# A change to a kernel

A Trainium2 kernel in raw Bass. Each change is traced through the code before it is run; then its result is given, and at the end why.

## The inputs

From the reference program:

~~~python
kernel_name = 'mk_decoder_postln_d2_seqx_r4_6bc367'
~~~

The reference program's inputs, by name, type and shape:

~~~text
x: float32 [4, 512, 256]
ctx_1024: float32 [4, 1024, 256]
L0_attn_norm_w: float32 [256]
L0_attn_Wq: float32 [256, 1024]
L0_attn_Wkv: float32 [256, 2048]
L0_attn_Wo: float32 [1024, 256]
L0_attn_q_gamma: float32 [16, 64]
L0_attn_k_gamma: float32 [16, 64]
L0_xattn_x1: float32 [1024, 256]
L0_xattn_W1: float32 [256, 256]
L0_xattn_b1: float32 [256]
L0_xattn_W2: float32 [256, 256]
L0_xattn_b2: float32 [256]
L0_xattn_W3: float32 [256, 256]
L0_xattn_b3: float32 [256]
L0_ffn_router_w: float32 [256, 8]
L0_ffn_w1: float32 [8, 256, 1024]
L0_ffn_b1: float32 [8, 1024]
L0_ffn_w2: float32 [8, 1024, 256]
L0_ffn_b2: float32 [8, 256]
L0_ffn_gamma: float32 [8, 256]
L0_ffn_beta: float32 [8, 256]
L1_attn_Wq: float32 [256, 256]
L1_attn_Wk: float32 [256, 256]
L1_attn_Wv: float32 [256, 256]
L1_attn_Wc: float32 [256, 256]
L1_attn_terrace_mix: float32 [64]
L1_attn_index_decays: float32 [16, 64]
L1_attn_mega_decays: float32 [16]
L1_xattn_ln_gamma: float32 [256]
L1_xattn_ln_beta: float32 [256]
L1_xattn_w_q: float32 [256, 1024]
L1_xattn_w_kv: float32 [256, 2048]
L1_xattn_w_out: float32 [1024, 256]
L1_xattn_b_out: float32 [256]
L1_xattn_gate: float32 [1]
L1_ffn_rW1: float32 [256, 512]
L1_ffn_rb1: float32 [512]
L1_ffn_rW2: float32 [512, 4]
L1_ffn_rb2: float32 [4]
L1_ffn_We1: float32 [4, 256, 1024]
L1_ffn_be1: float32 [4, 1024]
L1_ffn_We2: float32 [4, 1024, 256]
L1_ffn_be2: float32 [4, 256]
~~~

## The kernel

This version passes the check below. Parts that the changes do not touch are left out, as marked.

~~~python
import itertools
from contextlib import ExitStack
import concourse.bass as bass
from concourse import mybir
F32 = mybir.dt.float32
F32R = mybir.dt.float32r
BF16 = mybir.dt.bfloat16
ALU = mybir.AluOpType
ACT = mybir.ActivationFunctionType
AX = mybir.AxisListType
P = 128
B = 4
L = 512
D = 256
TC = L // P
KC = D // P
SC = 1024
LN_EPS = 1e-5
SLOTS = 23 * 256
ds = bass.ds
# ... lines 21 to 23 left out
def setup(nc, g, ctx, x):
    g.X = ctx.enter_context(nc.sbuf_tensor("X", [P, B * TC, D], F32))
    g.ident = ctx.enter_context(nc.sbuf_tensor("ident", [P, P], F32))
    g.ones = ctx.enter_context(nc.sbuf_tensor("ones", [P, 64], F32))
    g.neg_half = ctx.enter_context(nc.sbuf_tensor("neg_half", [P, 16], F32))
    g.bank = ctx.enter_context(nc.psum_tensor("bank", [P, 8, 512], F32))
# ... lines 30 to 54 left out
class Norm:
    def __init__(self, nc, c, name, t=None):
# ... lines 57 to 61 left out
        self.sum_ready = nc.alloc_semaphore(f"{name}_sum_ready")
# ... lines 63 to 66 left out
        self.banks_free = nc.alloc_semaphore(f"{name}_banks_free")
# ... lines 68 to 88 left out
def l0_attention(nc, g, x, norm_w, wq, wkv, wo, q_gamma_t, k_gamma_t):
# ... lines 90 to 94 left out
    HI, LO = 0, 1
    RMS_EPS = 1.1920929e-07
    X, ident, bank = g.X, g.ident, g.bank
    with ExitStack() as c:
        def sb(name, shape, dt=F32):
            return c.enter_context(nc.sbuf_tensor("a0_" + name, shape, dt))
        def sem(name):
            return nc.alloc_semaphore("a0_" + name)
# ... lines 103 to 113 left out
        xs = sb("xs", [P, TC, D])
        XS = sb("x_split", [P, 2, 2, KC, L], F32R)
# ... lines 116 to 123 left out
        E = sb("E", [P, ER, 2, L])
# ... lines 125 to 127 left out
        oT = sb("oT", [P, NP, L])
        ln = Norm(nc, c, "a0_ln")
        w_raw = E[:, :, :, :].rearrange("p r h n -> p (r h n)")
        w_loaded = [sem("wq_loaded"), sem("wk_loaded"), sem("wv_loaded")]
        wo_loaded, gam_loaded, gam_ready, made = sem("wo_loaded"), sem("gam_loaded"), sem("gam_ready"), sem("made")
        w_high, w_low = sem("w_high"), sem("w_low")
        ssq_ready, ms_ready, rs_ready, xs_ready = sem("ssq_ready"), sem("ms_ready"), sem("rs_ready"), sem("xs_ready")
        xtp_ready, xs_high, xs_low = sem("xtp_ready"), sem("xs_high"), sem("xs_low")
# ... lines 136 to 140 left out
        s_ready, tanh_ready, e_ready, es_ready = sem("s_ready"), sem("tanh_ready"), sem("e_ready"), sem("es_ready")
        av_ready, avs_ready = sem("av_ready"), sem("avs_ready")
        den_ready, dn_ready, rec_ready, oT_ready = sem("den_ready"), sem("dn_ready"), sem("rec_ready"), sem("oT_ready")
        last_oT_ready, out_ready = sem("last_oT_ready"), sem("out_ready")
# ... lines 145 to 210 left out
        def _(act):
# ... lines 212 to 216 left out
            def row_squares(b):
# ... lines 218 to 220 left out
                for t in range(TC):
                    if t:
                        act.wait_ge(ssq_ready, b * TC + t)
                    act.activation(sq_junk[:, :], X[:, b * TC + t, :], ACT.Square,
                                   accum_out=ssq[:, t:t + 1]).then_inc(ssq_ready, 1)
# ... lines 226 to 229 left out
            def high_x(b, kc, at):
                act.wait_ge(xtp_ready, KC * b + kc + 1)
                act.activation(XS[:, b % 2, HI, kc, :], bank[:, at, :], ACT.Copy, scale=nw[:, kc:kc + 1]).then_inc(xs_high, 1)
# ... lines 233 to 249 left out
            def exps(q, k):
# ... lines 251 to 260 left out
                for h in range(2):
                    act.activation(E[:, m % ER, h, :], bank[:, 2 * (k % 2) + h, :], ACT.Tanh,
                                   scale=rn[:, q % 3, k, 1, h:h + 1]).then_inc(tanh_ready, 1)
# ... lines 264 to 306 left out
        def _(dve):
# ... lines 308 to 324 left out
            def low_x(b, kc, at):
                dve.wait_ge(xs_high, KC * b + kc + 1)
                dve.scalar_tensor_tensor(out=XS[:, b % 2, LO, kc, :], in0=bank[:, at, :], scalar=nw[:, kc:kc + 1],
                                         in1=XS[:, b % 2, HI, kc, :].bitcast(F32), op0=ALU.mult, op1=ALU.subtract).then_inc(xs_low, 1)
# ... lines 329 to 361 left out
            def normalise(q):
                b, p = divmod(q, NP)
                dve.wait_ge(rec_ready, TC * q + TC)
                dve.wait_ge(avs_ready, q + 1)
                if p == 0 and b >= 1:
                    dve.wait_ge(out_ready, TC * b)
                dve.tensor_tensor(oT[:, p, :], avs[:, q % 2, :], rec[:, :], ALU.mult).then_inc(oT_ready, 1)
            def normalise_last(n):
# ... lines 370 to 372 left out
                dve.tensor_tensor(oT[:, NP - 1, cols], avs[:, LAST % 2, cols], rec[:, cols], ALU.mult).then_inc(last_oT_ready, 1)
            def add_out(b, t, at):
                dve.wait_ge(out_ready, TC * b + t + 1)
                dve.tensor_tensor(ln.t[:, t, :], bank[:, at, 0:D], X[:, b * TC + t, :], ALU.add).then_inc(ln.sum_ready, 1)
# ... lines 377 to 379 left out
            for h in range(2):
                rows = slice(DH * h, DH * h + DH)
                dve.tensor_scalar(gam1[rows, :, :], gam[rows, :, :, h], 1.0, (DH / CLAMP) ** 0.5, ALU.add, ALU.mult).then_inc(gam_ready, 1)
            dve.wait_ge(gam_ready, 2)
            dve.tensor_tensor(gq[:, :], gam1[:, 0, :], gam1[:, 1, :], ALU.mult).then_inc(gam_ready, 1)
# ... lines 385 to 441 left out
        def _(pe):
# ... lines 443 to 446 left out
            def turn_x(b, kc, at):
                pe.wait_ge(xs_ready, b * TC + TC)
                wait_bank(at)
                for t in range(TC):
                    i = pe.transpose(bank[:, at, t * P:t * P + P], xs[:, t, kc * P:kc * P + P], ident[:, :])
                i.then_inc(xtp_ready, 1)
                taken[at] = ((xs_low, KC * b + kc + 1),)
            TERMS = ((HI, LO), (LO, HI), (HI, HI))
# ... lines 455 to 466 left out
            def values(b, half, t, at):
# ... lines 468 to 495 left out
            def scores(q, k):
# ... lines 497 to 501 left out
                for n, (i, j) in enumerate(TERMS):
                    for h in range(2):
                        rows = slice(DH * h, DH * h + DH)
                        m = pe.matmul(bank[:, 2 * (k % 2) + h, :], KS[rows, q % 3, i, k * P:k * P + P], QS[rows, q % 2, j, :],
                                      start=(n == 0), stop=(n == 2))
                m.then_inc(s_ready, 1)
                for h in range(2):
                    taken[2 * (k % 2) + h] = ((tanh_ready, 2 * (TC * q + k) + h + 1),)
            def weighted(q, s):
                b, p = divmod(q, NP)
# ... lines 512 to 514 left out
                for k in (2 * s, 2 * s + 1):
                    pe.wait_ge(e_ready, TC * q + k + 1)
                    for h in range(2):
                        m = pe.matmul(bank[DH * h:DH * h + DH, 6, :], V[:, k, p * P + DH * h:p * P + DH * h + DH],
                                      E[:, (TC * q + k) % ER, h, :], start=(k == 0), stop=(k == TC - 1))
                m.then_inc(av_ready, 1)
# ... lines 521 to 528 left out
            def project_out(b, t, at):
                if t == 0:
                    pe.wait_ge(wo_loaded, 16)
                    pe.wait_ge(oT_ready, NP * b + NP)
                wait_bank(at)
                for p in range(NP):
                    m = pe.matmul(bank[:, at, 0:D], oT[:, p, t * P:t * P + P], w_o[:, p, :], start=(p == 0), stop=(p == NP - 1))
                m.then_inc(out_ready, 1)
                taken[at] = ((ln.sum_ready, TC * b + t + 1),)
            def part_out(t, first, end):
# ... lines 539 to 543 left out
                else:
                    pe.wait_ge(oT_ready, NP * (B - 1) + end)
                for p in range(first, end):
                    m = pe.matmul(bank[:, at, 0:D], oT[:, p, t * P:t * P + P], w_o[:, p, :], start=(p == 0), stop=(p == NP - 1))
                if end == NP:
                    m.then_inc(out_ready, 1)
            for kc in range(KC):
                turn_x(0, kc, 4 + kc)
# ... lines 552 to 557 left out
            values(0, 0, 0, 0)
            values(0, 0, 1, 1)
            head_norms(1, 7)
            values(0, 0, 2, 2)
            values(0, 0, 3, 3)
            for q in range(GP):
                b, p = divmod(q, NP)
                scores(q, 0)
                scores(q, 1)
                if q >= 1:
                    weighted(q - 1, 1)
# ... lines 569 to 573 left out
                if p == 1 and b >= 1:
                    for t, at in OUT[0]:
                        project_out(b - 1, t, at)
                if q == LAST:
                    part_out(0, 0, NP - 2)
                if p == 2 and b + 1 < B:
                    turn_x(b + 1, 0, 7)
                scores(q, 2)
                scores(q, 3)
                weighted(q, 0)
                if q >= 1:
                    denominators(q - 1)
                if v_unit(b, p):
                    values(*v_unit(b, p), 4)
                if q + 2 < GP:
                    head_norms(q + 2, 5)
                if p == 1 and b >= 1:
                    for t, at in OUT[1]:
                        project_out(b - 1, t, at)
                if p == 2 and b + 1 < B:
                    turn_x(b + 1, 1, 7)
                if q == LAST:
                    part_out(1, 0, NP - 2)
            weighted(LAST, 1)
            denominators(LAST)
            for t in range(TC):
                part_out(t, NP - 2 if t < 2 else 0, NP - 1)
            for t in range(TC):
                part_out(t, NP - 1, NP)
# ... lines 603 to 608 stand in the diff
            return c.enter_context(nc.sbuf_tensor("c0_" + name, shape, dt))
        def sem(name):
            return nc.alloc_semaphore("c0_" + name)
# ... lines 612 to 814 stand in the diff
BLOCK = 256
BC = BLOCK // P
def most_blocks(experts):
    return (2 * B * L + experts * (BLOCK - 1)) // BLOCK
class Routing:
    def __init__(self, nc, c, name, experts):
        self.blocks = most_blocks(experts)
        self.weight = c.enter_context(nc.sbuf_tensor(f"{name}_weight", [P, 2, NT, 1], F32))
        self.slot = c.enter_context(nc.sbuf_tensor(f"{name}_slot", [P, 2, NT], mybir.dt.uint32))
        self.block_expert = c.enter_context(nc.sbuf_tensor(f"{name}_block_expert", [P, self.blocks], mybir.dt.int32))
class TopTwo:
    def __init__(self, nc, c, name):
        self.score = c.enter_context(nc.sbuf_tensor(f"{name}_score", [P, NT, 8], F32))
        self.top = c.enter_context(nc.sbuf_tensor(f"{name}_top", [P, NT, 8], F32))
        self.index = c.enter_context(nc.sbuf_tensor(f"{name}_index", [P, NT, 8], mybir.dt.uint32))
        self.index_f = c.enter_context(nc.sbuf_tensor(f"{name}_index_f", [P, NT, 2], F32))
        self.expert = c.enter_context(nc.sbuf_tensor(f"{name}_expert", [P, 8], mybir.dt.int32))
        self.expert_f = c.enter_context(nc.sbuf_tensor(f"{name}_expert_f", [P, 8], F32))
        self.pick = c.enter_context(nc.sbuf_tensor(f"{name}_pick", [P, 2, NT, 8], F32))
# ... lines 834 to 840 left out
    def maxima(self, dve, tiles):
        for n in tiles:
            dve.max(self.top[:, n, :], self.score[:, n, :]).then_inc(self.top_ready, 1)
# ... lines 844 to 847 left out
    def picks(self, dve):
# ... lines 849 to 853 left out
        for k in range(2):
            dve.tensor_tensor(self.pick[:, k, :, :], self.expert_f[:, None, :].to_broadcast([P, NT, 8]),
                              self.index_f[:, :, k:k + 1].to_broadcast([P, NT, 8]), ALU.is_equal).then_inc(self.pick_ready, 1)
class Slots:
    def __init__(self, nc, c, name, experts, routing):
        def sb(n, shape, dt=F32):
            return c.enter_context(nc.sbuf_tensor(f"{name}_{n}", shape, dt))
# ... lines 861 to 863 left out
        self.before = sb("before", [P, P])
# ... lines 865 to 896 left out
    def assign(self, g, dve, top):
# ... lines 898 to 905 left out
        step(dve.tensor_scalar(self.full[:, :], top.expert_f[:, :], float(BLOCK), None, ALU.mult))
# ... lines 907 to 909 left out
        before = g.bank[:, 3, 0:P].rearrange("p (n e) -> p n e", e=8)
# ... lines 911 to 913 left out
        step(dve.tensor_tensor(self.started[:, :, :], self.cum[:, NT, :, None].to_broadcast([P, 8, 8]),
                               self.full[:, None, :].to_broadcast([P, 8, 8]), ALU.is_gt))
# ... lines 916 to 931 left out
class TurnX:
    def __init__(self, nc, c, name, banks):
        self.banks = banks
        self.xTb = c.enter_context(nc.sbuf_tensor(f"{name}_xTb", [P, 2, KC, L], F32))
        self.turned = nc.alloc_semaphore(f"{name}_turned")
        self.xTb_ready = nc.alloc_semaphore(f"{name}_xTb_ready")
    def turn(self, g, pe, b):
        before = b - (1 if self.banks[0] == self.banks[1] else 2)
        if before >= 0:
            pe.wait_ge(self.xTb_ready, KC * (before + 1))
        for kc in range(KC):
            for t in range(TC):
                i = pe.transpose(g.bank[:, self.banks[b % 2] + kc, t * P:t * P + P], g.X[:, b * TC + t, kc * P:kc * P + P], g.ident[:, :])
            i.then_inc(self.turned, 1)
    def take(self, g, dve, b):
        for kc in range(KC):
            dve.wait_ge(self.turned, b * KC + kc + 1)
            dve.tensor_copy(self.xTb[:, b % 2, kc, :], g.bank[:, self.banks[b % 2] + kc, :]).then_inc(self.xTb_ready, 1)
def l0_router(nc, g, routing, router_w):
    E = 8
    with ExitStack() as c:
        def sb(name, shape, dt=F32):
            return c.enter_context(nc.sbuf_tensor("r0_" + name, shape, dt))
        def sem(name):
            return nc.alloc_semaphore("r0_" + name)
# ... lines 957 to 959 left out
        turn, top = TurnX(nc, c, "r0", (0, 4)), TopTwo(nc, c, "r0_top")
        slots = Slots(nc, c, "r0_slots", E, routing)
        w_loaded, logits_ready, logits_kept = sem("w_loaded"), sem("logits_ready"), sem("logits_kept")
# ... lines 963 to 965 left out
        def _(sp):
            sp.dma_start(w[:, :, :], router_w.rearrange("(k p) e -> p k e", p=P)).then_inc(w_loaded, 16)
            sp.wait_ge(w_loaded, 16)
# ... lines 969 to 973 left out
        def _(act):
            act.wait_ge(diff_ready, 1)
            act.activation(weight[:, 1, :, :], diff[:, :, :], ACT.Exp).then_inc(exp_ready, 1)
        @block.tensor
        def _(pe):
            def logits(b):
                if b == 0:
                    pe.wait_ge(w_loaded, 16)
                pe.wait_ge(turn.xTb_ready, b * KC + KC)
# ... lines 983 to 996 left out
        def _(dve):
            def keep_logits(b):
                dve.wait_ge(logits_ready, b + 1)
                dve.tensor_copy(top.score[:, b * TC:b * TC + TC, :],
                                g.bank[:, (2, 6)[b % 2], 0:TC * E].rearrange("p (t e) -> p t e", e=E)).then_inc(logits_kept, 1)
# ... lines 1002 to 1014 left out
            dve.tensor_tensor(diff[:, :, :], top.top[:, :, 1:2], top.top[:, :, 0:1], ALU.subtract).then_inc(diff_ready, 1)
# ... lines 1016 to 1018 left out
            dve.reciprocal(weight[:, 0, :, :], den[:, :, :]).then_inc(weight_ready, 1)
            dve.wait_ge(weight_ready, 2)
            dve.tensor_tensor(weight[:, 1, :, :], weight[:, 1, :, :], weight[:, 0, :, :], ALU.mult).then_inc(weight_ready, 1)
            dve.wait_ge(weight_ready, 3)
            slots.assign(g, dve, top)
def l1_router(nc, g, routing, rw1, rb1, rw2, rb2):
    E, RC = 4, 4
    with ExitStack() as c:
        def sb(name, shape, dt=F32):
            return c.enter_context(nc.sbuf_tensor("r1_" + name, shape, dt))
        def sem(name):
            return nc.alloc_semaphore("r1_" + name)
        w1 = sb("w1", [P, KC, RC * P])
        b1 = sb("b1", [P, RC])
        w2 = sb("w2", [P, RC, E])
# ... lines 1034 to 1036 left out
        mx, sub, ex = sb("mx", [P, NT]), sb("sub", [P, NT, E]), sb("ex", [P, NT, E])
        sums, rsum = sb("sums", [P, NT]), sb("rsum", [P, NT])
        turn, top = TurnX(nc, c, "r1", (0, 0)), TopTwo(nc, c, "r1_top")
        slots = Slots(nc, c, "r1_slots", E, routing)
        w_loaded, b_loaded, h_ready, rh_ready = sem("w_loaded"), sem("b_loaded"), sem("h_ready"), sem("rh_ready")
# ... lines 1042 to 1045 left out
        def _(sp):
            sp.dma_start(w1[:, :, :], rw1.rearrange("(k p) n -> p k n", p=P)).then_inc(w_loaded, 16)
            sp.dma_start(w2[:, :, :], rw2.rearrange("(k p) e -> p k e", p=P)).then_inc(w_loaded, 16)
            sp.dma_start(b1[:, :], rb1).then_inc(b_loaded, 16)
            sp.dma_start(b2row[:, :], rb2.partition_broadcast(P)).then_inc(b_loaded, 16)
            sp.wait_ge(w_loaded, 32)
# ... lines 1052 to 1130 left out
def experts(nc, g, name, E, routing, w1, b1, w2, b2, gamma=None, beta=None, eps=None, out=None):
    X, bank = g.X, g.bank
# ... lines 1133 to 1137 left out
    with ExitStack() as c:
        def sb(n, shape, dt=F32):
            return c.enter_context(nc.sbuf_tensor(f"{name}_{n}", shape, dt))
        def sem(n):
            return nc.alloc_semaphore(f"{name}_{n}")
# ... lines 1143 to 1148 left out
        xs = sb("xs", [P, 2, BC, D])
# ... lines 1150 to 1152 left out
        xb = sb("xb", [P, BC, D])
# ... lines 1154 to 1160 left out
        ln = Norm(nc, c, name + "_ln")
# ... lines 1162 to 1167 left out
        w1_loaded, w1h_ready, w1l_ready = sem("w1_loaded"), sem("w1h_ready"), sem("w1l_ready")
        turned, xTh_ready, xT_ready = sem("turned"), sem("xTh_ready"), sem("xT_ready")
        h_ready, hT_ready = sem("h_ready"), sem("hT_ready")
        out_ready, out_taken = sem("out_ready"), sem("out_taken")
        xb_ready, st_ready, mv_ready = sem("xb_ready"), sem("st_ready"), sem("mv_ready")
        ve_ready, rstd_ready, z_ready, o_ready = sem("ve_ready"), sem("rstd_ready"), sem("z_ready"), sem("o_ready")
# ... lines 1174 to 1259 left out
        def _(pe):
            def turn(pair, u):
                pe.wait_ge(x_loaded[u], pair * 16 + 16)
                for kc in range(KC):
                    for t in range(BC):
                        i = pe.transpose(bank[:, 2, kc * BLOCK + t * P:kc * BLOCK + t * P + P],
                                         xs[:, u, t, kc * P:kc * P + P], g.ident[:, :])
                i.then_inc(turned, 1)
# ... lines 1268 to 1405 left out
def l1_attention(nc, g, w_qkv_t, w_c_t, mix2, index_decays_t2, mega_decays):
# ... lines 1407 to 1415 left out
    X, ident, bank = g.X, g.ident, g.bank
    with ExitStack() as c:
        def sb(name, shape, dt=F32):
            return c.enter_context(nc.sbuf_tensor("t1_" + name, shape, dt))
        def sem(name):
            return nc.alloc_semaphore("t1_" + name)
# ... lines 1422 to 1433 left out
        xT = sb("xT", [P, KC, L])
# ... lines 1435 to 1442 left out
        VS = sb("VS", [P, 2, TC - 1, H, 32])
        E = sb("E", [P, 2, 4, L])
# ... lines 1445 to 1447 left out
        sums, rsum = sb("sums", [P, 2, 4]), sb("rsum", [P, 2, 4])
# ... lines 1449 to 1460 left out
        ln = Norm(nc, c, "t1_ln")
        parts = nc.dram_tensor("t1_parts", [B, 2, 2, 2, P, L], F32).ap()
        queries = nc.dram_tensor("t1_queries", [B, 2, P, L], F32).ap()
        w_loaded, wc_loaded, small_loaded = sem("w_loaded"), sem("wc_loaded"), sem("small_loaded")
# ... lines 1465 to 1467 left out
        xtp_ready, xT_ready = sem("xtp_ready"), sem("xT_ready")
# ... lines 1469 to 1475 left out
        s_ready, t_ready, t_half = sem("s_ready"), sem("t_ready"), sem("t_half")
        nmax_ready, nmax_t_ready = sem("nmax_ready"), sem("nmax_t_ready")
        e_ready, et_ready = sem("e_ready"), sem("et_ready")
        rsum_ready, R_ready = sem("rsum_ready"), sem("R_ready")
        ett_ready, EtT_ready = sem("ett_ready"), sem("EtT_ready")
        w_ready, av_ready = sem("w_ready"), sem("av_ready")
# ... lines 1482 to 1486 left out
        yt_ready, yT_ready, out_ready = sem("yt_ready"), sem("yT_ready"), sem("out_ready")
# ... lines 1488 to 1610 left out
            def exps(n, h):
                u, keys = 4 * n + h, (n % TC + 1) * P
                if h == 0 and n >= 2:
                    act.wait_ge(w_ready, n - 1)
                act.wait_ge(nmax_ready, u + 1)
                act.activation(E[:, n % 2, h, 0:keys], bank[:, u % 3, 0:keys], ACT.Exp,
                               bias=nmax[:, n % 2, h:h + 1], accum_out=sums[:, n % 2, h:h + 1]).then_inc(e_ready, 1)
# ... lines 1618 to 1717 left out
            def maxima(n, h):
                u, keys = 4 * n + h, (n % TC + 1) * P
                dve.wait_ge(s_ready, u + 1)
                dve.tensor_reduce(nmax[:, n % 2, h:h + 1], bank[:, u % 3, 0:keys], AX.X, ALU.max, negate=True).then_inc(nmax_ready, 1)
# ... lines 1722 to 1778 left out
            def add_out(b):
                for half in range(2):
                    dve.wait_ge(out_ready, 2 * b + half + 1)
                    for t in (2 * half, 2 * half + 1):
                        dve.tensor_tensor(ln.t[:, t, :], bank[:, 6 + half, D * (t % 2):D * (t % 2) + D], X[:, TC * b + t, :],
                                          ALU.add).then_inc(ln.sum_ready, 1)
# ... lines 1785 to 1821 left out
            def turn_x(b):
                for kc in range(KC):
                    wait_bank(6 + kc)
                    for t in range(TC):
                        i = pe.transpose(bank[:, 6 + kc, t * P:t * P + P], X[:, TC * b + t, kc * P:kc * P + P], ident[:, :])
                    i.then_inc(xtp_ready, 1)
                    taken[6 + kc] = ((xT_ready, KC * b + kc + 1),)
# ... lines 1829 to 1990 left out
    NS = SC // P
# ... lines 1992 to 1994 left out
    HI, LO = 0, 1
    X, ident, bank = g.X, g.ident, g.bank
    with ExitStack() as c:
        def sb(name, shape, dt=F32):
            return c.enter_context(nc.sbuf_tensor("c1_" + name, shape, dt))
        def sem(name):
            return nc.alloc_semaphore("c1_" + name)
# ... lines 2002 to 2008 left out
        XS = sb("x_split", [P, 2, KC, L], F32R)
        V = sb("V", [P, NS, INNER])
        E = sb("E", [P, ER, 2, L])
        oT = sb("oT", [P, NP, L])
# ... lines 2013 to 2015 left out
        nm = sb("nm", [P, TC, P])
# ... lines 2017 to 2024 left out
        ln = Norm(nc, c, "c1_ln")
        pre = Norm(nc, c, "c1_pre", ln.t)
        xn = ln.t
        small_loaded, wv_loaded, wo_loaded = sem("small_loaded"), sem("wv_loaded"), sem("wo_loaded")
        w_loaded, ctx_loaded = sem("w_loaded"), sem("ctx_loaded")
# ... lines 2030 to 2032 left out
        xtp_ready, xnT_ready, xs_high, xs_low = sem("xtp_ready"), sem("xnT_ready"), sem("xs_high"), sem("xs_low")
# ... lines 2034 to 2036 left out
        rough_ready, half_ready, nm_ready = sem("rough_ready"), sem("half_ready"), sem("nm_ready")
        mt_ready, MT_ready = sem("mt_ready"), sem("MT_ready")
        s_ready, e_ready, es_ready = sem("s_ready"), sem("e_ready"), sem("es_ready")
        av_ready, avs_ready = sem("av_ready"), sem("avs_ready")
        den_ready, dn_ready, rec_ready, oT_ready = sem("den_ready"), sem("dn_ready"), sem("rec_ready"), sem("oT_ready")
        xb_ready, out_ready = sem("xb_ready"), sem("out_ready")
# ... lines 2043 to 2142 left out
            def high_x(b, kc):
                act.wait_ge(xtp_ready, KC * b + kc + 1)
                if b >= 1:
                    act.wait_ge(xs_low, KC * (b - 1) + kc + 1)
                act.activation(xnT[:, kc, :], bank[:, 7, :], ACT.Identity, bias=gam_bet[:, 1, kc:kc + 1],
                               scale=gam_bet[:, 0, kc:kc + 1]).then_inc(xnT_ready, 1)
                act.wait_ge(xnT_ready, KC * b + kc + 1)
                act.activation(XS[:, HI, kc, :], xnT[:, kc, :], ACT.Copy).then_inc(xs_high, 1)
# ... lines 2151 to 2251 left out
            def low_x(b, kc):
                dve.wait_ge(xs_high, KC * b + kc + 1)
                dve.tensor_tensor(XS[:, LO, kc, :], xnT[:, kc, :], XS[:, HI, kc, :].bitcast(F32), ALU.subtract).then_inc(xs_low, 1)
# ... lines 2255 to 2266 left out
            def maxima(q, t):
                dve.wait_ge(half_ready, NS * q + 2 * t + 2)
                if q >= 1:
                    dve.wait_ge(mt_ready, 2 * (q - 1) + t // 2 + 1)
                dve.tensor_tensor(nm[:, t, 0:P:DH], half_max[:, 2 * t % 4, :], half_max[:, 2 * t % 4 + 1, :], ALU.min).then_inc(nm_ready, 1)
# ... lines 2272 to 2277 left out
            def normalise(q):
                b, p = divmod(q, NP)
                dve.wait_ge(rec_ready, 4 * q + 4)
                dve.wait_ge(avs_ready, q + 1)
                if p == 0 and b >= 1:
                    dve.wait_ge(out_ready, TC * b)
                dve.tensor_tensor(oT[:, p, :], avs[:, q % 2, :], rec[:, :], ALU.mult).then_inc(oT_ready, 1)
# ... lines 2285 to 2299 left out
            def add_out(b, t, at):
                dve.wait_ge(xb_ready, b + 1)
                dve.wait_ge(out_ready, TC * b + t + 1)
                dve.scalar_tensor_tensor(out=ln.t[:, t, :], in0=bank[:, at, 0:D], scalar=tg[:, 0:1], in1=ln.t[:, t, :],
                                         op0=ALU.mult, op1=ALU.add).then_inc(ln.sum_ready, 1)
# ... lines 2305 to 2389 left out
            def turn_x(b, kc):
                pe.wait_ge(pre.x_ready, b * TC + TC)
                wait_bank(7)
                for t in range(TC):
                    i = pe.transpose(bank[:, 7, t * P:t * P + P], xn[:, t, kc * P:kc * P + P], ident[:, :])
                i.then_inc(xtp_ready, 1)
                taken[7] = (xnT_ready, KC * b + kc + 1)
# ... lines 2397 to 2417 left out
            def values(b, half, s, at):
                wait_bank(at)
                for n, (kc, (i, j)) in enumerate(itertools.product(range(KC), TERMS)):
                    m = pe.matmul(bank[:, at, :], CS[:, i, kc, s * P:s * P + P], wv[:, j, kc, half * 512:half * 512 + 512],
                                  start=(n == 0), stop=(n == 5))
                m.then_inc(v_ready, 1)
                taken[at] = (V_ready, NS * (2 * b + half) + s + 1)
# ... lines 2425 to 2616 left out
~~~

## The check

Each version is built for the chip and then run in the instruction-level simulator with its race detector on. The run must end, and the outputs must be finite and agree with the reference within bounds. A version can fail by a data race, a semaphore race, a deadlock, NaN or inf, wrong values, a read of memory that it has not written, or a refusal by the build. The simulator fills memory that was never written with NaN and refuses most reads of bytes that still belong to an earlier tile. The race detector takes semaphore waits and drains, with what follows from them, as order. Queue order serves between TensorE's matmuls and transposes, except in the row-tile case below; on another engine it does not order a compute instruction's write after an earlier compute instruction's read, whatever the distance. It also counts as data races, when nothing orders them, two engines on one PSUM bank and 32-partition quadrant, reads included; two matmuls from different row tiles of one tiling mode into one bank and quadrant; and two Pool instructions in which different Q7 cores both read or both write the same 16 partitions, the cores being counted from each operand's start partition. A wait on an engine's compute instruction covers its earlier compute instructions. Most reads of SBUF or PSUM bytes last written under another tensor's name are refused, padding included.

## Change 1, to the kernel above

~~~diff
--- before.py
+++ after.py
@@ -603,6 +603,7 @@
 def l0_cross_attention(nc, g, ctx_rows, x1_t, w1_t, b1, w2_t, b2, w3_t, b3):
     SCALE = 8 ** -0.5
     NS = SC // P
+    NT0 = B * TC
     X, ident, bank = g.X, g.ident, g.bank
     with ExitStack() as c:
         def sb(name, shape, dt=F32):
@@ -612,203 +613,253 @@
         ctx = sb("ctx", [P, B * NS, D])
         x1T = sb("x1T", [P, KC, SC])
         w1, w2, w3 = sb("w1", [P, KC, D]), sb("w2", [P, KC, D]), sb("w3", [P, KC, D])
+        w2_rows = sb("w2_rows", [P, KC, D])
+        w23 = sb("w23", [P, KC, D])
         bias = sb("bias", [P, 2, KC])
-        b3row = sb("b3row", [P, D])
-        v1T = sb("v1T", [P, KC, SC])
-        xT = sb("xT", [P, KC, L])
-        xs = sb("xs", [P, TC, D])
-        xb = sb("xb", [P, TC, D])
-        mx, nm = sb("mx", [P, TC]), sb("nm", [P, TC])
-        sums, rsum = sb("sums", [P, TC]), sb("rsum", [P, TC])
+        b3row, b23row = sb("b3row", [P, D]), sb("b23row", [P, D])
+        VS = sb("VS", [P, 2, KC, SC], F32R)
+        XS = sb("XS", [P, 2, 2, KC, L], F32R)
+        xb = sb("xb", [P, 2, TC, D])
+        mx, nm = sb("mx", [P, 2 * TC]), sb("nm", [P, 2 * TC])
+        sums, rsum = sb("sums", [P, 2 * TC]), sb("rsum", [P, 2 * TC])
         E = sb("E", [P, 2, SC])
-        ET = sb("ET", [P, 2, NS, P])
-        v5 = sb("v5", [P, 2, D])
-        v5T = sb("v5T", [P, KC, L])
-        v6T = sb("v6T", [P, KC, L])
+        ET = sb("ET", [P, 2, NS, L])
+        oT = sb("oT", [P, KC, L])
         ln = Norm(nc, c, "c0_ln")
-        w_loaded, ctx_loaded, small_loaded = sem("w_loaded"), sem("ctx_loaded"), sem("small_loaded")
-        v1_ready, v1_kept = sem("v1_ready"), sem("v1_kept")
-        xs_ready = sem("xs_ready")
-        xtp_ready, xT_ready, xb_ready = sem("xtp_ready"), sem("xT_ready"), sem("xb_ready")
+        w1_loaded, w23_loaded, small_loaded = sem("w1_loaded"), sem("w23_loaded"), sem("small_loaded")
+        ctx_loaded = [sem(f"ctx_loaded_{b}") for b in range(B)]
+        v1_ready, v1_high, v1_low = sem("v1_ready"), sem("v1_high"), sem("v1_low")
+        w2t_ready, w2_kept, w23_ready, w23_kept, b23_ready = (sem("w2t_ready"), sem("w2_kept"), sem("w23_ready"), sem("w23_kept"),
+                                                               sem("b23_ready"))
+        xtp_ready, x_high, x_low, xb_ready = sem("xtp_ready"), sem("x_high"), sem("x_low"), sem("xb_ready")
         s_ready, mx_ready, nm_ready, e_ready = sem("s_ready"), sem("mx_ready"), sem("nm_ready"), sem("e_ready")
-        et_ready = sem("et_ready")
-        et0_kept, et1_kept = sem("et0_kept"), sem("et1_kept")
-        av_ready, rsum_ready, v5_ready = sem("av_ready"), sem("rsum_ready"), sem("v5_ready")
-        v5t_ready, v5T_ready = sem("v5t_ready"), sem("v5T_ready")
-        v6_ready, v6T_ready, v7_ready = sem("v6_ready"), sem("v6T_ready"), sem("v7_ready")
+        et_ready, et0_kept, et1_kept, rsum_ready = sem("et_ready"), sem("et0_kept"), sem("et1_kept"), sem("rsum_ready")
+        o_ready, oT_ready, out_ready = sem("o_ready"), sem("oT_ready"), sem("out_ready")
         block = c.enter_context(nc.Block())
+        HI, LO = 0, 1
         @block.sync
         def _(sp):
-            sp.dma_start(w1[:, :, :], w1_t.rearrange("(k p) n -> p k n", p=P)).then_inc(w_loaded, 16)
-            sp.dma_start(x1T[:, :, :], x1_t.rearrange("(k p) n -> p k n", p=P)).then_inc(w_loaded, 16)
-            sp.dma_start(w2[:, :, :], w2_t.rearrange("(k p) n -> p k n", p=P)).then_inc(w_loaded, 16)
-            sp.dma_start(w3[:, :, :], w3_t.rearrange("(k p) n -> p k n", p=P)).then_inc(w_loaded, 16)
-            sp.dma_start(ctx[:, :, :], ctx_rows.rearrange("b (k p) d -> p (b k) d", p=P)).then_inc(ctx_loaded, 16)
-            sp.wait_ge(w_loaded, 64)
-            sp.wait_ge(ctx_loaded, 16)
+            sp.dma_start(w1[:, :, :], w1_t.rearrange("(k p) n -> p k n", p=P)).then_inc(w1_loaded, 16)
+            sp.dma_start(x1T[:, :, :], x1_t.rearrange("(k p) n -> p k n", p=P)).then_inc(w1_loaded, 16)
+            sp.dma_start(w2[:, :, :], w2_t.rearrange("(k p) n -> p k n", p=P)).then_inc(w23_loaded, 16)
+            sp.dma_start(w3[:, :, :], w3_t.rearrange("(k p) n -> p k n", p=P)).then_inc(w23_loaded, 16)
+            for b in range(B):
+                sp.dma_start(ctx[:, b * NS:b * NS + NS, :], ctx_rows[b].rearrange("(k p) d -> p k d", p=P)).then_inc(ctx_loaded[b], 16)
+            for b in range(B):
+                sp.wait_ge(ctx_loaded[b], 16)
         @block.gpsimd
         def _(pool):
-            pool.wait_ge(small_loaded, 48)
-            with pool.Fori(0, B) as b:
+            pool.wait_ge(b23_ready, 1)
+            for b in range(B):
+                if b >= 2:
+                    pool.wait_ge(ln.sum_ready, TC * (b - 1))
                 for t in range(TC):
-                    pool.tensor_tensor(xb[:, t, :], X[:, b * TC + t, :], b3row[:, :], ALU.add).then_inc(xb_ready, 1)
+                    pool.tensor_tensor(xb[:, b % 2, t, :], X[:, b * TC + t, :], b23row[:, :], ALU.add).then_inc(xb_ready, 1)
                 ln.rstd(g, pool, b)
         @block.scalar
         def _(act):
             act.dma_start(bias[:, 0, :], b1).then_inc(small_loaded, 16)
             act.dma_start(bias[:, 1, :], b2).then_inc(small_loaded, 16)
             act.dma_start(b3row[:, :], b3.partition_broadcast(P)).then_inc(small_loaded, 16)
+            def high_x(b):
+                if b >= 2:
+                    act.wait_ge(s_ready, TC * (b - 1))
+                for kc in range(KC):
+                    act.wait_ge(xtp_ready, b * KC + kc + 1)
+                    act.activation(XS[:, b % 2, HI, kc, :], bank[:, 6 + kc, :], ACT.Copy).then_inc(x_high, 1)
+            def exps(n):
+                if n >= 2:
+                    act.wait_ge(et_ready, 2 * (n - 1))
+                act.wait_ge(nm_ready, n + 1)
+                m = slice(n % (2 * TC), n % (2 * TC) + 1)
+                s = bank[:, 2 * (n % 2):2 * (n % 2) + 2, :].rearrange("p a n -> p (a n)")
+                act.activation(E[:, n % 2, :], s, ACT.Exp, bias=nm[:, m], scale=SCALE, accum_out=sums[:, m]).then_inc(e_ready, 1)
+            def keep(n):
+                b, t = divmod(n, TC)
+                if b >= 2 and t == 0:
+                    act.wait_ge(o_ready, KC * (b - 1))
+                act.wait_ge(et_ready, 2 * n + 1)
+                act.activation(ET[:, b % 2, 0:4, t * P:t * P + P], bank[:, 4, :].rearrange("p (k n) -> p k n", k=4),
+                               ACT.Copy).then_inc(et0_kept, 1)
+            def keep_o(b):
+                if b >= 1:
+                    act.wait_ge(out_ready, TC * b)
+                for e in range(KC):
+                    act.wait_ge(o_ready, KC * b + e + 1)
+                    act.activation(oT[:, e, :], bank[:, 6 + e, :], ACT.Copy).then_inc(oT_ready, 1)
+            high_x(0)
             act.wait_ge(small_loaded, 48)
             for n in range(4):
                 e, s = n // 2, n % 2
                 act.wait_ge(v1_ready, n + 1)
-                act.activation(v1T[:, e, s * 512:s * 512 + 512], bank[:, n, :], ACT.Identity,
-                               bias=bias[:, 0, e:e + 1]).then_inc(v1_kept, 1)
-            with act.Fori(0, B) as b:
-                for kc in range(KC):
-                    act.wait_ge(xtp_ready, b * KC + kc + 1)
-                    act.activation(xT[:, kc, :], bank[:, 6 + kc, :], ACT.Copy).then_inc(xT_ready, 1)
-                def exps(t):
-                    if t >= 2:
-                        act.wait_ge(et_ready, b * 2 * TC + 2 * (t - 1))
-                    act.wait_ge(nm_ready, b * TC + t + 1)
-                    s = bank[:, 2 * (t % 2):2 * (t % 2) + 2, :].rearrange("p a n -> p (a n)")
-                    act.activation(E[:, t % 2, :], s, ACT.Exp, bias=nm[:, t:t + 1], scale=SCALE,
-                                   accum_out=sums[:, t:t + 1]).then_inc(e_ready, 1)
-                def keep(t):
-                    if t >= 2:
-                        act.wait_ge(av_ready, b * TC + t - 1)
-                    act.wait_ge(et_ready, b * 2 * TC + 2 * t + 1)
-                    act.activation(ET[:, t % 2, 0:4, :].rearrange("p k n -> p (k n)"), bank[:, 4, :], ACT.Copy).then_inc(et0_kept, 1)
-                def weighted(t):
-                    act.wait_ge(av_ready, b * TC + t + 1)
-                    act.wait_ge(rsum_ready, b * TC + t + 1)
-                    if t >= 2:
-                        act.wait_ge(v5t_ready, b * TC + t - 1)
-                    act.activation(v5[:, t % 2, :], bank[:, 6, 0:D], ACT.Copy, scale=rsum[:, t:t + 1]).then_inc(v5_ready, 1)
-                exps(0)
-                exps(1)
-                for t in range(TC):
-                    keep(t)
-                    if t + 2 < TC:
-                        exps(t + 2)
-                    weighted(t)
-                for e in range(KC):
-                    act.wait_ge(v6_ready, b * KC + e + 1)
-                    act.activation(v6T[:, e, :], bank[:, e, :], ACT.Identity, bias=bias[:, 1, e:e + 1]).then_inc(v6T_ready, 1)
+                act.activation(VS[:, HI, e, s * 512:s * 512 + 512], bank[:, n, :], ACT.Identity,
+                               bias=bias[:, 0, e:e + 1]).then_inc(v1_high, 1)
+            exps(0)
+            act.wait_ge(w2t_ready, 1)
+            act.activation(w2_rows[:, :, :].rearrange("p k n -> p (k n)"), bank[:, 6, :], ACT.Copy).then_inc(w2_kept, 1)
+            exps(1)
+            act.wait_ge(w23_ready, 1)
+            act.activation(w23[:, :, :].rearrange("p k n -> p (k n)"), bank[:, 7, :], ACT.Copy).then_inc(w23_kept, 1)
+            for n in range(NT0):
+                b, t = divmod(n, TC)
+                keep(n)
+                if t == 2 and b + 1 < B:
+                    high_x(b + 1)
+                if n + 2 < NT0:
+                    exps(n + 2)
+                if t == 3:
+                    keep_o(b)
         @block.vector
         def _(dve):
-            dve.sem_inc(ln.banks_free, TC)
-            dve.tensor_copy(xs[:, :, :], X[:, 0:TC, :]).then_inc(xs_ready, 1)
-            with dve.Fori(0, B) as b:
-                def maxima(t):
-                    dve.wait_ge(s_ready, b * TC + t + 1)
-                    s = bank[:, 2 * (t % 2):2 * (t % 2) + 2, :]
-                    dve.tensor_reduce(mx[:, t:t + 1], s, AX.XY, ALU.max).then_inc(mx_ready, 1)
-                    dve.wait_ge(mx_ready, b * TC + t + 1)
-                    dve.tensor_scalar(nm[:, t:t + 1], mx[:, t:t + 1], -SCALE, None, ALU.mult).then_inc(nm_ready, 1)
-                def keep(t):
-                    if t >= 2:
-                        dve.wait_ge(av_ready, b * TC + t - 1)
-                    dve.wait_ge(et_ready, b * 2 * TC + 2 * t + 2)
-                    dve.tensor_copy(ET[:, t % 2, 4:8, :].rearrange("p k n -> p (k n)"), bank[:, 5, :]).then_inc(et1_kept, 1)
-                    dve.wait_ge(e_ready, b * TC + t + 1)
-                    dve.reciprocal(rsum[:, t:t + 1], sums[:, t:t + 1]).then_inc(rsum_ready, 1)
-                def keep_v5T(t):
-                    dve.wait_ge(v5t_ready, b * TC + t + 1)
-                    dve.tensor_copy(v5T[:, :, t * P:t * P + P], bank[:, 7, 0:2 * P].rearrange("p (k n) -> p k n", k=KC)).then_inc(v5T_ready, 1)
-                maxima(0)
-                maxima(1)
+            def low_x(b):
+                if b >= 2:
+                    dve.wait_ge(s_ready, TC * (b - 1))
+                for kc in range(KC):
+                    dve.wait_ge(x_high, b * KC + kc + 1)
+                    dve.tensor_tensor(XS[:, b % 2, LO, kc, :], bank[:, 6 + kc, :], XS[:, b % 2, HI, kc, :].bitcast(F32),
+                                      ALU.subtract).then_inc(x_low, 1)
+            def maxima(n):
+                m = slice(n % (2 * TC), n % (2 * TC) + 1)
+                dve.wait_ge(s_ready, n + 1)
+                dve.tensor_reduce(mx[:, m], bank[:, 2 * (n % 2):2 * (n % 2) + 2, :], AX.XY, ALU.max).then_inc(mx_ready, 1)
+                dve.wait_ge(mx_ready, n + 1)
+                dve.tensor_scalar(nm[:, m], mx[:, m], -SCALE, None, ALU.mult).then_inc(nm_ready, 1)
+            def keep(n):
+                b, t = divmod(n, TC)
+                m = slice(n % (2 * TC), n % (2 * TC) + 1)
+                if b >= 2 and t == 0:
+                    dve.wait_ge(o_ready, KC * (b - 1))
+                dve.wait_ge(et_ready, 2 * n + 2)
+                dve.tensor_copy(ET[:, b % 2, 4:8, t * P:t * P + P], bank[:, 5, :].rearrange("p (k n) -> p k n", k=4)).then_inc(et1_kept, 1)
+                dve.wait_ge(e_ready, n + 1)
+                dve.reciprocal(rsum[:, m], sums[:, m]).then_inc(rsum_ready, 1)
+            def add_out(b):
+                dve.wait_ge(xb_ready, b * TC + TC)
+                dve.wait_ge(rsum_ready, b * TC + TC)
                 for t in range(TC):
-                    keep(t)
-                    if t >= 1:
-                        keep_v5T(t - 1)
-                    if t + 2 < TC:
-                        maxima(t + 2)
-                keep_v5T(TC - 1)
-                dve.wait_ge(xb_ready, b * TC + TC)
-                for t in range(TC):
-                    dve.wait_ge(v7_ready, b * TC + t + 1)
-                    dve.tensor_tensor(ln.t[:, t, :], bank[:, 2 + t, 0:D], xb[:, t, :], ALU.add).then_inc(ln.sum_ready, 1)
-                dve.wait_ge(ln.sum_ready, b * TC + TC)
-                dve.sem_inc(ln.banks_free, TC)
-                dve.tensor_copy(xs[:, :, :], X[:, ds((b + 1) % B * TC, TC), :]).then_inc(xs_ready, 1)
+                    m = (b * TC + t) % (2 * TC)
+                    dve.wait_ge(out_ready, b * TC + 2 * (t // 2) + 2)
+                    dve.scalar_tensor_tensor(out=ln.t[:, t, :], in0=bank[:, 6 + t // 2, D * (t % 2):D * (t % 2) + D],
+                                             scalar=rsum[:, m:m + 1], in1=xb[:, b % 2, t, :], op0=ALU.mult, op1=ALU.add).then_inc(ln.sum_ready, 1)
                 ln.stats(g, dve, b)
+            def normalise(b):
                 ln.apply(dve, lambda t: X[:, b * TC + t, :], b)
+            low_x(0)
+            dve.wait_ge(small_loaded, 48)
+            for n in range(4):
+                e, s = n // 2, n % 2
+                dve.wait_ge(v1_high, n + 1)
+                dve.scalar_tensor_tensor(out=VS[:, LO, e, s * 512:s * 512 + 512], in0=bank[:, n, :], scalar=bias[:, 0, e:e + 1],
+                                         in1=VS[:, HI, e, s * 512:s * 512 + 512].bitcast(F32), op0=ALU.add, op1=ALU.subtract).then_inc(v1_low, 1)
+            maxima(0)
+            maxima(1)
+            dve.wait_ge(w23_ready, 2)
+            dve.tensor_tensor(b23row[:, :], bank[:, 6, 0:D], b3row[:, :], ALU.add).then_inc(b23_ready, 1)
+            for n in range(NT0):
+                b, t = divmod(n, TC)
+                keep(n)
+                if n + 2 < NT0:
+                    maxima(n + 2)
+                if t == 0 and b >= 1:
+                    add_out(b - 1)
+                if t == 2 and b + 1 < B:
+                    low_x(b + 1)
+                if t == 2 and b >= 1:
+                    normalise(b - 1)
+            add_out(B - 1)
+            normalise(B - 1)
         @block.tensor
         def _(pe):
-            pe.wait_ge(w_loaded, 64)
+            TERMS = ((HI, LO), (LO, HI), (HI, HI))
+            def turn_x(b):
+                if b == 1:
+                    pe.wait_ge(b23_ready, 1)
+                    pe.wait_ge(w23_kept, 1)
+                if b >= 2:
+                    pe.wait_ge(ln.sum_ready, TC * (b - 1))
+                for kc in range(KC):
+                    for t in range(TC):
+                        i = pe.transpose(bank[:, 6 + kc, t * P:t * P + P], X[:, b * TC + t, kc * P:kc * P + P], ident[:, :])
+                    i.then_inc(xtp_ready, 1)
+            def scores(n):
+                b, t = divmod(n, TC)
+                if t == 0:
+                    pe.wait_ge(x_low, KC * b + KC)
+                if n == 0:
+                    pe.wait_ge(v1_low, 4)
+                if n >= 2:
+                    pe.wait_ge(e_ready, n - 1)
+                for s in range(2):
+                    for j, (kc, (i, k)) in enumerate(itertools.product(range(KC), TERMS)):
+                        m = pe.matmul(bank[:, 2 * (n % 2) + s, :], XS[:, b % 2, i, kc, t * P:t * P + P],
+                                      VS[:, k, kc, s * 512:s * 512 + 512], start=(j == 0), stop=(j == 5))
+                m.then_inc(s_ready, 1)
+            def turn(n):
+                pe.wait_ge(e_ready, n + 1)
+                for half in range(2):
+                    if n >= 1:
+                        pe.wait_ge(et1_kept if half else et0_kept, n)
+                    for k in range(4):
+                        s = (4 * half + k) * P
+                        i = pe.transpose(bank[:, 4 + half, k * P:k * P + P], E[:, n % 2, s:s + P], ident[:, :])
+                    i.then_inc(et_ready, 1)
+            def weighted(b):
+                pe.wait_ge(ctx_loaded[b], 16)
+                if b + 1 < B:
+                    pe.wait_ge(x_low, KC * (b + 1) + KC)
+                elif b >= 1:
+                    pe.wait_ge(ln.sum_ready, TC * b)
+                pe.wait_ge(et0_kept, TC * b + TC)
+                pe.wait_ge(et1_kept, TC * b + TC)
+                for e in range(KC):
+                    for k in range(NS):
+                        i = pe.matmul(bank[:, 6 + e, :], ctx[:, b * NS + k, e * P:e * P + P], ET[:, b % 2, k, :],
+                                      start=(k == 0), stop=(k == NS - 1))
+                    i.then_inc(o_ready, 1)
+            def project_out(b):
+                pe.wait_ge(oT_ready, KC * b + KC)
+                for t in range(TC):
+                    for kc in range(KC):
+                        i = pe.matmul(bank[:, 6 + t // 2, D * (t % 2):D * (t % 2) + D], oT[:, kc, t * P:t * P + P], w23[:, kc, :],
+                                      start=(kc == 0), stop=(kc == KC - 1))
+                    i.then_inc(out_ready, 1)
+            turn_x(0)
+            pe.wait_ge(w1_loaded, 32)
             for n in range(4):
                 e, s = n // 2, n % 2
                 for kc in range(KC):
                     i = pe.matmul(bank[:, n, :], w1[:, kc, e * P:e * P + P], x1T[:, kc, s * 512:s * 512 + 512],
                                   start=(kc == 0), stop=(kc == KC - 1))
                 i.then_inc(v1_ready, 1)
-            pe.wait_ge(v1_kept, 4)
-            pe.wait_ge(ctx_loaded, 16)
-            with pe.Fori(0, B) as b:
-                pe.wait_ge(ln.banks_free, b * TC + TC)
-                pe.wait_ge(xs_ready, b + 1)
-                for kc in range(KC):
-                    for t in range(TC):
-                        i = pe.transpose(bank[:, 6 + kc, t * P:t * P + P], xs[:, t, kc * P:kc * P + P], ident[:, :])
-                    i.then_inc(xtp_ready, 1)
-                pe.wait_ge(xT_ready, b * KC + KC)
-                def scores(t):
-                    if t >= 2:
-                        pe.wait_ge(e_ready, b * TC + t - 1)
-                    for s in range(2):
-                        for kc in range(KC):
-                            i = pe.matmul(bank[:, 2 * (t % 2) + s, :], xT[:, kc, t * P:t * P + P],
-                                          v1T[:, kc, s * 512:s * 512 + 512], start=(kc == 0), stop=(kc == KC - 1))
-                    i.then_inc(s_ready, 1)
-                def turn(t):
-                    pe.wait_ge(e_ready, b * TC + t + 1)
-                    for half in range(2):
-                        if t >= 1:
-                            pe.wait_ge(et1_kept if half else et0_kept, b * TC + t)
-                        for k in range(4):
-                            s = (4 * half + k) * P
-                            i = pe.transpose(bank[:, 4 + half, k * P:k * P + P], E[:, t % 2, s:s + P], ident[:, :])
-                        i.then_inc(et_ready, 1)
-                def values(t):
-                    pe.wait_ge(et0_kept, b * TC + t + 1)
-                    pe.wait_ge(et1_kept, b * TC + t + 1)
-                    if t >= 1:
-                        pe.wait_ge(v5_ready, b * TC + t)
-                    for k in range(NS):
-                        i = pe.matmul(bank[:, 6, 0:D], ET[:, t % 2, k, :], ctx[:, b * NS + k, :],
-                                      start=(k == 0), stop=(k == NS - 1))
-                    i.then_inc(av_ready, 1)
-                def turn_v5(t):
-                    pe.wait_ge(v5_ready, b * TC + t + 1)
-                    if t >= 1:
-                        pe.wait_ge(v5T_ready, b * TC + t)
-                    for kc in range(KC):
-                        i = pe.transpose(bank[:, 7, kc * P:kc * P + P], v5[:, t % 2, kc * P:kc * P + P], ident[:, :])
-                    i.then_inc(v5t_ready, 1)
-                scores(0)
-                scores(1)
-                for t in range(TC):
-                    turn(t)
-                    if t >= 1:
-                        turn_v5(t - 1)
-                    if t + 2 < TC:
-                        scores(t + 2)
-                    values(t)
-                turn_v5(TC - 1)
-                pe.wait_ge(v5T_ready, b * TC + TC)
+            pe.wait_ge(w23_loaded, 32)
+            pe.wait_ge(x_low, KC)
+            for e, kc in itertools.product(range(KC), range(KC)):
+                i = pe.transpose(bank[:, 6, e * D + kc * P:e * D + kc * P + P], w2[:, kc, e * P:e * P + P], ident[:, :])
+            i.then_inc(w2t_ready, 1)
+            scores(0)
+            scores(1)
+            pe.wait_ge(w2_kept, 1)
+            for kc in range(KC):
                 for e in range(KC):
-                    for kc in range(KC):
-                        i = pe.matmul(bank[:, e, :], w2[:, kc, e * P:e * P + P], v5T[:, kc, :],
-                                      start=(kc == 0), stop=(kc == KC - 1))
-                    i.then_inc(v6_ready, 1)
-                pe.wait_ge(v6T_ready, b * KC + KC)
-                for t in range(TC):
-                    for kc in range(KC):
-                        i = pe.matmul(bank[:, 2 + t, 0:D], v6T[:, kc, t * P:t * P + P], w3[:, kc, :],
-                                      start=(kc == 0), stop=(kc == KC - 1))
-                    i.then_inc(v7_ready, 1)
+                    i = pe.matmul(bank[:, 7, kc * D:kc * D + D], w2_rows[:, e, kc * P:kc * P + P], w3[:, e, :],
+                                  start=(e == 0), stop=(e == KC - 1))
+            i.then_inc(w23_ready, 1)
+            pe.wait_ge(small_loaded, 48)
+            for e in range(KC):
+                i = pe.matmul(bank[:, 6, 0:D], bias[:, 1, e:e + 1].to_broadcast([P, P]), w3[:, e, :], start=(e == 0), stop=(e == KC - 1))
+            i.then_inc(w23_ready, 1)
+            for n in range(NT0):
+                b, t = divmod(n, TC)
+                if t == 1 and b >= 1:
+                    project_out(b - 1)
+                turn(n)
+                if t == 2 and b + 1 < B:
+                    turn_x(b + 1)
+                if n + 2 < NT0:
+                    scores(n + 2)
+                if t == 3:
+                    weighted(b)
+            project_out(B - 1)
 NT = B * TC
 FF = 1024
 FC = FF // P
~~~

### Trace

1. Hunks in order.
   - `NT0 = B * TC` = 16 score tiles.
   - Buffers: `v1T`, `xT`, `xs`, `v5`, `v5T`, `v6T` go. `w2_rows`, `w23`, `b23row`, `VS`/`XS` (F32R high and low parts) and `oT` come. `xb` and `ET` grow, and statistics get 8 columns.
   - Semaphores: the loads are split (`w1_loaded`, `w23_loaded`, `ctx_loaded[b]`), `x_high`/`x_low`, `v1_high`/`v1_low`, `w23_ready`, `o_ready` and `out_ready` are added, and the `banks_free` increments are removed.
   - Pool: an unrolled loop with `xb[:, b % 2]`.
   - ACT, DVE, PE: the per-batch `Fori` becomes one pipeline over n = 0..15. Banks 0-3 hold scores, 4-5 turned E, 6-7 x, o and the projection.

2. Space. The new buffers per partition: VS 16 KiB, XS 16, xb 8, ET 32, oT 4, w2_rows 2, w23 2, b23row 1, which is 81 KiB. Those removed or replaced: v1T 8, xT 4, xs 4, xb 4, ET 8, v5 2, v5T 4, v6T 4, which is 38 KiB. With X 16, ctx 32, x1T 8, the three weights 6, E 8 and b3row 1, the printed part comes to about 152 KiB, plus ident and a Norm whose size is left out. The Trainium skill's SBUF page gives about 208 KiB usable, so the sum raises no fault.

3. Does the algebra hold? Formerly `v6 = v5 @ w2 + b2` and `v7 = v6 @ w3`. The transposes put block (kc, e) of w2 at `e * D + kc * P` of bank 6, so `w2_rows[:, e, kc * P:...]` is a legal lhsT, and `w23[:, kc, :]` is the sum over e of w2 block times w3 block. The bias product gives b2 @ w3 on every row. `add_out` scales by `rsum` and adds x plus b23, which equals the old result. Bank 7 takes two groups one after the other in separate halves; the first is finished before the second start clears bits, and only bits are cleared. Closed.

4. Startup on banks 6 and 7. `turn_x(0)` fills 6 then 7; `high_x(0)` waits `xtp_ready` 1 and 2; `low_x(0)` waits `x_high` 1 and 2, so `x_low` reaches 2. PE waits `pe.wait_ge(x_low, KC)` before w2 is turned into bank 6. Banks 0-3 hold v1; ACT writes the high part, DVE the low, and `pe.wait_ge(v1_low, 4)` holds scores(0). All six first writes precede the matmuls that read XS[0] and VS. Closed.

5. Startup chain. scores(0) and scores(1) raise `s_ready` to 2. DVE maxima(0) and maxima(1) need exactly 1 and 2. ACT exps(0) follows `nm_ready` 1, then the bank 6 copy gives `w2_kept`, and PE makes w23 in bank 7 and the bias row in bank 6. DVE waits `w23_ready` 2 and writes `b23row`; b3row was covered by `small_loaded` 48. ACT reads bank 7 after `w23_ready` 1. No cycle here.

6. Loop trip n = 0. PE turn(0) waits `e_ready` 1 and raises `et_ready` to 2; scores(2) waits `e_ready` 1, giving `s_ready` 3. ACT keep(0), exps(2). DVE keep(0), maxima(2) at `s_ready` 3. Trip n = 1 likewise: scores(3) gives `s_ready` 4, and maxima(3) needs 4. Both run through.

7. Trip n = 2 (b = 0, t = 2), PE side. turn(2) waits `e_ready` 3 and `et0_kept`/`et1_kept` 2. `turn_x(1)` waits `b23_ready` and `w23_kept`, both met, and raises `xtp_ready` to 4. Then scores(4): `divmod(4, 4)` is (1, 0), so `if t == 0: pe.wait_ge(x_low, KC * b + KC)` needs `x_low` >= 4. The value so far is 2, from `low_x(0)`.

8. Trip n = 2, ACT side. The order is keep(2), then `high_x(b + 1)`, then exps(4). `high_x(1)` has no `s_ready` wait at b = 1, so `x_high` reaches 4. ACT then stands at `nm_ready` 5 in exps(4).

9. Trip n = 2, DVE side. The printed order is `keep(n)`, then `if n + 2 < NT0: maxima(n + 2)`, then the add_out line (skipped, t = 2), then `if t == 2 and b + 1 < B: low_x(b + 1)`. keep(2) passes with `et_ready` 6 and `e_ready` 3. maxima(4) opens with `dve.wait_ge(s_ready, n + 1)`, that is 5. Can another instruction supply the fifth increment? `s_ready` is raised only by `m.then_inc(s_ready, 1)` in scores, once per tile, and four have run. The fifth is scores(4), which waits for `x_low` 4. The only increments of `x_low` are in `low_x`, and `low_x(1)` stands behind maxima(4) in the same DVE stream.

10. Is there an escape? The wait sits in DVE's own stream, and the Trainium skill calls the VectorE queue strict FIFO, so `low_x(1)` cannot pass it. PE is likewise stopped at its own wait before scores(4). The cycle is DVE maxima(4) → PE scores(4) → DVE low_x(1), which stands behind maxima(4). ACT hangs on `nm_ready` 5; Pool has filled xb for b = 0 and stands in Norm or beyond.

11. Remaining places, briefly. xb reuse at b = 2 waits `sum_ready` 4, raised by the DVE reads. `ln.t` rewritten by add_out(b) after normalise(b - 1) is covered by the `mx_ready` self-wait in maxima in between, and at the end by `rsum_ready` 16. XS[0] reuse waits `s_ready` 4. oT is rewritten only after `out_ready` TC * b. These would hold if reached. Norm's body is left out.

12. Weighing. The startup shows no unordered access, and the operands examined are legal on their engines. At n = 2 the DVE places the maximum of tile 4 before the low part that tile 4's scores need. This depends on no timing and is met on every schedule, before any output of this phase. The forecast is a hang.

Verdict before the run: it deadlocks (chance of passing: 3 in 100).

### Result

The version deadlocked.

~~~text
DeadlockException: Deadlock detected!
simulate(): machine quiescent with 20 timeline(s) still parked — deadlock:
  core 0 I-6219: parked on SemWait { wait: SyncWait { sync_type: semaphore, id: 111, ant_name: Some("c0_ln_mv_ready"), wait_mode: sem_ge_imm, wait_value: Some(4), wait_reg: None }, receive_overhead_ns: 8 }
  core 0 I-6296: parked on SemWait { wait: SyncWait { sync_type: semaphore, id: 137, ant_name: Some("c0_nm_ready"), wait_mode: sem_ge_imm, wait_value: Some(5), wait_reg: None }, receive_overhead_ns: 8 }
  core 0 I-6433: parked on SemWait { wait: SyncWait { sync_type: semaphore, id: 135, ant_name: Some("c0_s_ready"), wait_mode: sem_ge_imm, wait_value: Some(5), wait_reg: None }, receive_overhead_ns: 7 }
[cut]
~~~

## Trying a fix

Steps 7 to 10 found this fault. The `c0_s_ready` wait for 5 is DVE's `maxima(4)`; the `c0_nm_ready` wait for 5 is ACT's `exps(4)`. The `c0_ln_mv_ready` line, wait 4, is likely Pool in `ln.rstd` for batch 0. A repair must put `low_x(b + 1)` ahead of `maxima(n + 2)`.

~~~diff
--- before.py
+++ after.py
@@ -759,10 +759,10 @@
                 b, t = divmod(n, TC)
                 keep(n)
+                if t == 2 and b + 1 < B:
+                    low_x(b + 1)
                 if n + 2 < NT0:
                     maxima(n + 2)
                 if t == 0 and b >= 1:
                     add_out(b - 1)
-                if t == 2 and b + 1 < B:
-                    low_x(b + 1)
                 if t == 2 and b >= 1:
                     normalise(b - 1)
~~~

`low_x(1)` needs only `x_high` 4, which follows `turn_x(1)`; it gives `x_low` 4, then scores(4) and maxima(4) run. The same order serves n = 6 and 10, where `turn_x` waits for sums made at n = 4 and 8. Banks 6 and 7 keep their waits, and two maxima still separate each `normalise` from the next `add_out`. The remaining risk is a fault the hang hid, such as a wait that the unprinted `ln.stats` lacks, or the values themselves. Chance of passing: 86 in 100.

The patched version passed the check.

The run confirms that `low_x(b + 1)` ahead of `maxima(n + 2)` removes the hang and that the values pass; the patched version was not run on a chip. It cures the fault. The maxima that now stand behind `low_x(b + 1)` already needed that low part, so no part of the change is lost. "two maxima still separate each `normalise`" fails for `normalise(2)`: before `add_out(3)` stands the `rsum_ready` wait for 16. The reading of `c0_ln_mv_ready` and the `ln.stats` risk are guesses at left-out lines.

## Why change 1 failed

The rule is the code's own program order: a wait is met only by increments that can still run. Before the change the look-ahead stopped at the batch's end with `if t + 2 < TC:`, so no maximum waited for a tile whose x was prepared later in DVE's stream.

A chip would hang too: the code's waits cannot be met, and the Trainium skill calls the VectorE queue strict FIFO and names unsatisfiable waits as a cause of hangs.

The trace in hindsight. The cause was found, and steps 7 to 10 decided it. The message prints two of the parked waits that they name; the wait for `x_low` 4 is not among its printed lines and follows from the code. Step 4 is false in "All six first writes precede the matmuls that read XS[0] and VS": twelve instructions write them, four for XS[0] and eight for VS. The ordering it claims still holds.

Step 10 left Pool's position open; the `c0_ln_mv_ready` wait for 4 puts it likely in `ln.rstd`. Step 11's claims about `ln.t` rest in part on the left-out Norm body. The failing run did not reach them; the patched version did, and no race was reported. No second fault was named, and none showed.

To carry over. When per-batch loops become one pipeline that looks ahead two tiles, walk each engine's stream at the last trips before a batch boundary. Check that no engine waits for a tile's result ahead of its own share of preparing that tile's operands.
